# A change to a kernel

A Trainium2 kernel in raw Bass. Each change is traced through the code before it is run; then its result is given, and at the end why.

## The inputs

From the reference program:

~~~python
kernel_name = 'mk_flamingo_gated_d2_seqx_r8_46d71f'
~~~

The reference program's inputs, by name, type and shape:

~~~text
x: float32 [8, 100, 256]
ctx_512: float32 [8, 1444, 64]
g_xattn: float32 [2]
g_ffn: float32 [2]
L0_xattn_Wq: float32 [256, 256]
L0_xattn_Wkv_expand: float32 [512, 64]
L0_xattn_Wout: float32 [256, 256]
L0_ffn_router_w: float32 [8, 256]
L0_ffn_gate_up_proj: float32 [8, 256, 1024]
L0_ffn_down_proj: float32 [8, 512, 256]
L0_ffn_shared_gate_w: float32 [256, 512]
L0_ffn_shared_up_w: float32 [256, 512]
L0_ffn_shared_down_w: float32 [512, 256]
L1_xattn_Wq: float32 [2048, 256]
L1_xattn_w_kc_q: float32 [16, 128, 192]
L1_xattn_w_kc_kv: float32 [16, 128, 64]
L1_xattn_W_qr: float32 [16, 192, 64]
L1_xattn_W_kr: float32 [16, 64, 64]
L1_xattn_Wo: float32 [256, 2048]
L1_ffn_ln1_w: float32 [256]
L1_ffn_ln2_w: float32 [256]
L1_ffn_Wq: float32 [256, 4096]
L1_ffn_Wk: float32 [256, 512]
L1_ffn_Wv: float32 [256, 512]
L1_ffn_Wo: float32 [4096, 256]
L1_ffn_Wr: float32 [256, 32]
L1_ffn_expert_bias: float32 [32]
L1_ffn_Wg: float32 [32, 256, 128]
L1_ffn_Wu: float32 [32, 256, 128]
L1_ffn_Wd: float32 [32, 128, 256]
L1_ffn_Wsg: float32 [256, 128]
L1_ffn_Wsu: float32 [256, 128]
L1_ffn_Wsd: float32 [128, 256]
~~~

## The kernel

This version passes the check below. Parts that the changes do not touch are left out, as marked.

~~~python
import concourse.bass as bass
from concourse import mybir
from contextlib import ExitStack
fp32 = mybir.dt.float32
fp32r = mybir.dt.float32r
bf16 = mybir.dt.bfloat16
u32 = mybir.dt.uint32
ALU = mybir.AluOpType
ACT = mybir.ActivationFunctionType
AX = mybir.AxisListType
def flamingo(nc, a, out, scratch, sorted_x, sorted_y):
    P = 128
    B, S, D = a["ctx_T"].shape[0], a["rope_q"].shape[2], a["xT"].shape[0]
    T = B * S
# ... lines 15 to 17 left out
    SK, DC = a["ctx_T"].shape[2], a["ctx_T"].shape[1] // 2
    EPS = 1e-5
    MASKED = -1e30
    HPC = 8
# ... lines 22 to 30 left out
    KT = 12
    KP = -(-SK // KT)
    KL = SK - (KT - 1) * KP
    HQ = H1 * S
    MT = -(-HQ // P)
    SEG = [(0, 482), (482, 482), (964, SK - 964)]
    GC = 4 * S
# ... lines 38 to 42 left out
    U0 = B * NC
    SCALE0 = float(HD0) ** -0.5
    SCALE1 = float(P) ** -0.5
    ctx = ExitStack()
    with ctx:
        def sb(name, shape, dt=fp32, stack=ctx):
            return stack.enter_context(nc.sbuf_tensor(name, shape, dt))
# ... lines 50 to 57 left out
        identb = sb("identb", [P, P], bf16)
        mean_w = sb("mean_w", [P, P])
        causal = sb("causal", [S, S], bf16)
# ... lines 61 to 80 left out
        PS = ctx.enter_context(nc.psum_tensor("PS", [P, 8, 512], fp32))
# ... lines 82 to 92 left out
        att0 = dict(D=sb("d0", [S, 3, HPC, S], stack=st), P=sb("p0", [S, 2, HPC, S], stack=st),
                    T=sb("pt0", [S, 2, HPC, S], stack=st), mx=sb("mx0", [S, 2, HPC], stack=st),
# ... lines 95 to 148 left out
        qs = sb("qs", [P, B, H1, S], fp32r, stack=st)
        krt = sb("krt", [P, SK], stack=st)
        ksw1 = sb("ksw1", [P, SK], stack=st)
        kcosT = sb("kcosT", [P, SK], stack=st)
        ksinT = sb("ksinT", [P, SK], stack=st)
        kcosN = sb("kcosN", [KP, KT, DC], stack=st)
        ksinN = sb("ksinN", [KP, KT, DC], stack=st)
        kvn = sb("kvn", [KP, 2, KT, DC], stack=st)
        kvs = rstd[0:KP, 0:KT * DC].rearrange("p (t d) -> p t d", d=DC)
        st2 = ExitStack()
        wqhT = sb("wqhT", [P, 2, HI, NC, P], stack=st2)
        kcq = sb("kcq", [P, 2, HI, QB], stack=st2)
        wqrT = sb("wqrT", [DC, 2, HI, 2, QH], stack=st2)
        wkrT = sb("wkrT", [DC, 2, HI, 2, DC], stack=st2)
        wohT = sb("wohT", [P, 2, HI, D], stack=st2)
        kckv = sb("kckv", [P, 2, HI, DC], stack=st2)
        wp = sb("wp", [QH, H1, 2, P], stack=st2)
        ropeq = sb("ropeq", [QH, 4, S], stack=st2)
        qhk = sb("qhk", [P, 2, HALF], stack=st2)
        qlo = sb("qlo", [P, 2, HALF], fp32r, stack=st2)
        rp = sb("rp", [QH, 2, 4, HALF], stack=st2)
        rr = sb("rr", [QH, 2, 2, HALF], stack=st2)
# ... lines 171 to 181 stand in the diff
        nml = sb("nml", [MT, P], fp32r, stack=st3)
        accp = [t.rearrange("p (g n) -> p g n", g=2) for t in (xc[0:KP, 0], hT[0:KP, 1])]
        accd = xc[0:KP, 1].rearrange("p (g n) -> p g n", g=2)
        craw, crec, csum = sq[:, 0, 0:GC], sq[:, 0, GC:2 * GC], sq[:, 1, 0:GC]
        cx = hT[:, 0].rearrange("p (j s) -> p j s", s=S)
        st3.close()
        st.close()
        QRING = 10
# ... lines 190 to 193 left out
        st2 = ExitStack()
        kr = sb("kr", [P, G2, T], stack=st2)
        v2 = sb("v2", [S, B, G2 * P], stack=st2)
        wq2 = sb("wq2", [P, NC, HG * P], stack=st2)
        wo2 = sb("wo2", [P, HG, D], stack=st2)
        wqh = sb("wqh", [P, NC, HG * P], fp32r, stack=st2)
        wql = sb("wql", [P, NC, HG * P], fp32r, stack=st2)
        woh = sb("woh", [P, HG, D], fp32r, stack=st2)
        wol = sb("wol", [P, HG, D], fp32r, stack=st2)
        h1h = sb("h1h", [P, NC, T], fp32r, stack=st2)
        h1l = sb("h1l", [P, NC, T], fp32r, stack=st2)
        q2 = sb("q2", [P, QRING, HALF], stack=st2)
        qsw = sb("qsw", [P, 2, HALF], stack=st2)
        qt = sb("qt", [P, 2, HALF], stack=st2)
# ... lines 208 to 214 stand in the diff
        wk2 = sb("wk2", [P, NC, G2 * P], stack=st3)
        wv2 = sb("wv2", [P, NC, G2 * P], stack=st3)
        ksw = sb("ksw", [P, 4, HALF], stack=st3)
        tk = sb("tk", [P, 4, HALF], stack=st3)
        st3.close()
        st3 = ExitStack()
        o2h = sb("o2h", [P, 3, 4, HB, S], fp32r, stack=st3)
        o2l = sb("o2l", [P, 3, 4, HB, S], fp32r, stack=st3)
        st3.close()
        st2.close()
# ... lines 225 to 240 left out
        ROOTS = ("n0", "n1", "n2", "n3", "r0", "r1")
# ... lines 242 to 244 left out
        at = {k: sem(f"att_{k}") for k in ATT}
# ... lines 246 to 257 left out
        xb = {k: sem(f"xb_{k}") for k in ("tab", "ldt", "ldn", "rot", "nrot", "z", "one", "kth", "kl", "q2", "fill", "free",
                                          "nmx", "nmh", "qm", "s", "ex", "ap", "ad", "pv", "raw", "sums", "inv", "cx")}
        fs = {k: sem(f"f_{k}") for k in ("ldk", "k", "kw", "kc", "ka", "v", "ve",
                                         "ldq", "ldo", "q", "qw", "qc", "qs", "qa", "o", "oa")}
        XQ = 2 * H1
        fs.update(hs=xa["qh"], wqh=xa["qhi"], wql=xa["qlo"], woh=xa["qhe"], wol=xa["qst"], ol=xa["qb"])
# ... lines 264 to 268 left out
            eng.wait_ge(stage, turn * ENG)
        ST_N0, ST_PROJ0, ST_ATT0, ST_OUT0, ST_N1, ST_MOE0, ST_N2 = range(1, 8)
        NA = H1 // HI
        ST_XA, ST_XB = ST_N2 + 1, ST_N2 + 2
        ST_N3 = ST_XB + 1
        ST_F, ST_R1 = ST_N3 + 1, ST_N3 + 2
# ... lines 275 to 281 stand in the diff
        def slots_before_rows(b):
            return NU + 1 + (0 if b == 0 else NU + 1 + (b - 1) * (NU + 2))
        def slot_sums(i):
            p, late = (i + 1) // 2, i % 2 == 0
            first = NU + 1 + (0 if p == 0 else NU + 2 + (p - 1) * (NU + 4) - (0 if p < B else NU + 1))
            units = UNITS[KT + 5 if late else 7] if p + 1 < B else 0
            return first + units + (2 if late and p >= 1 else 0)
        def unit_columns(m):
            return slice(m * P, m * P + P) if m < MT - 1 else slice(HQ - P, HQ)
# ... lines 291 to 302 left out
        def half(h):
            return slice(h * HALF, (h + 1) * HALF)
        def toks(b):
            return slice(b * S, (b + 1) * S)
        @block.sync
        def _(sp):
# ... lines 309 to 315 left out
            sp.dma_start(graw[:, 0:2], a["g_xattn"].rearrange("(o n) -> o n", o=1).to_broadcast([P, 2])).then_inc(ld_small, 16)
            sp.dma_start(graw[:, 2:4], a["g_ffn"].rearrange("(o n) -> o n", o=1).to_broadcast([P, 2])).then_inc(ld_small, 16)
# ... lines 318 to 321 left out
            sp.dma_start(ebias[:], a["L1_ffn_expert_bias"].rearrange("(o n) -> o n", o=1).to_broadcast([S, E1])).then_inc(ld_small, 16)
# ... lines 323 to 325 left out
            sp.dma_start(sorted_x.rearrange("(n p) d -> p n d", p=P), zerof[:, None, :].to_broadcast([P, NT, D])).then_inc(ms0["zero"], 16)
# ... lines 327 to 348 left out
            for w, src in ((wsg, "L0_ffn_shared_gate_w"), (wsu, "L0_ffn_shared_up_w"), (wsd, "L0_ffn_shared_down_w")):
                sp.dma_start(w[:], a[src].rearrange("(c p) n -> p c n", p=P)).then_inc(ms0["wsh"], 16)
# ... lines 351 to 383 left out
            def load_turned(b):
                sp.dma_start(krt[:], a["ctx_T"][b]).then_inc(xb["ldt"], 16)
# ... lines 386 to 465 left out
        def _(pool):
# ... lines 467 to 483 left out
            pool.affine_select(out=ident[:], in_=ident[:], compare_op=ALU.not_equal, fill=1.0, base=0,
                               pattern=[[-1, P]], channel_multiplier=1).then_inc(made, 1)
            pool.affine_select(out=causal[:], in_=causal[:], compare_op=ALU.is_ge, fill=MASKED, base=0,
                               pattern=[[-1, S]], channel_multiplier=1).then_inc(made, 1)
            pool.affine_select(out=hmask[:], in_=hmask[:], compare_op=ALU.is_ge, fill=0.0, base=0,
                               pattern=[[-HD0, HPC]], channel_multiplier=1).then_inc(made, 1)
            pool.affine_select(out=below0[:], in_=below0[:], compare_op=ALU.is_ge, fill=0.0, base=-1,
                               pattern=[[1, E0], [-1, E0]], channel_multiplier=0).then_inc(made, 1)
            pool.affine_select(out=sooner[:], in_=sooner[:], compare_op=ALU.is_ge, fill=0.0, base=-1,
                               pattern=[[1, S]], channel_multiplier=-1).then_inc(made, 1)
            pool.wait_ge(made, 18)
            pool.affine_select(out=hmask[:], in_=hmask[:], compare_op=ALU.is_ge, fill=0.0, base=HD0 - 1,
                               pattern=[[HD0, HPC]], channel_multiplier=-1).then_inc(made, 1)
            pool.tensor_copy(identb[:], ident[:]).then_inc(made, 1)
            for t in range(ST_N0, ST_ATT0):
                end_stage(pool, t)
            def normalise(m, n0, u):
# ... lines 501 to 503 left out
                pool.tensor_tensor(m["P"][:, u % 2], m["D"][:, u % 3],
                                   m["sm"][:, u % 3, :, None].to_broadcast([S, HPC, S]), ALU.mult).then_inc(at["norm"], 1)
            def expand_keys(u):
# ... lines 507 to 509 left out
                pool.tensor_tensor(kx[:, u % 4], k0T[:, c, None, toks(b)].to_broadcast([P, HPC, S]),
                                   hmask[:, :, None].to_broadcast([P, HPC, S]), ALU.mult).then_inc(p0["kx"], 1)
# ... lines 512 to 531 left out
            def low_weights(m, ms, v, slot, first):
# ... lines 533 to 535 left out
                pool.tensor_tensor(m["wl"][:, slot], m["wf"][:, slot], m["wh"][:, slot].bitcast(fp32),
                                   ALU.subtract).then_inc(ms["wlo"], 1)
# ... lines 538 to 550 left out
            def rotate_turned(b, n):
                g, k = n // 3, n % 3
                cols = slice(SEG[g][0], SEG[g][0] + SEG[g][1])
                if k == 0:
# ... lines 555 to 557 left out
                    pool.tensor_tensor(ksw1[:, cols], ksw1[:, cols], ksinT[:, cols], ALU.mult).then_inc(xb["rot"], 1)
                elif k == 1:
                    pool.tensor_tensor(krt[:, cols], krt[:, cols], kcosT[:, cols], ALU.mult).then_inc(xb["rot"], 1)
                else:
                    pool.wait_ge(xb["rot"], 9 * b + 3 * g + 2)
                    pool.tensor_tensor(krt[:, cols], krt[:, cols], ksw1[:, cols], ALU.add).then_inc(xb["rot"], 1)
            def rotate_values(b, k):
                kv = kvn[:, b % 2]
                if k == 0:
                    pool.wait_ge(xb["tab"], 64)
                    pool.wait_ge(xb["ldn"], 32 * (b + 1))
                    pool.tensor_tensor(kvs, kvs, ksinN[:], ALU.mult).then_inc(xb["nrot"], 1)
                elif k == 1:
                    pool.tensor_tensor(kv, kv, kcosN[:], ALU.mult).then_inc(xb["nrot"], 1)
                else:
                    pool.wait_ge(xb["nrot"], 3 * b + 2)
                    pool.tensor_tensor(kv, kv, kvs, ALU.add).then_inc(xb["nrot"], 1)
            for u in range(2 * H1):
                pool.wait_ge(xa["rp"], 4 * u + 4)
                if u >= 2:
                    pool.wait_ge(xa["qp"], u - 1)
                pool.tensor_tensor(rr[:, u % 2, 0], rp[:, u % 2, 0], rp[:, u % 2, 1], ALU.subtract).then_inc(xa["rr"], 1)
                pool.tensor_tensor(rr[:, u % 2, 1], rp[:, u % 2, 2], rp[:, u % 2, 3], ALU.add).then_inc(xa["rr"], 1)
                if 7 <= u < 25 and u % 2:
                    rotate_turned(0, (u - 7) // 2)
                elif u in (25, 27, 29):
# ... lines 584 to 595 stand in the diff
                    return
                pool.wait_ge(xb["ex"], n + 1)
                acc = accp[i % 2]
                if t == 1:
                    if i >= 2:
                        pool.wait_ge(xb["ad"], 3 * i - 3)
                    pool.tensor_tensor(acc, prob[:, (n - 1) % RING], prob[:, n % RING], ALU.add).then_inc(xb["ap"], 1)
                else:
                    pool.wait_ge(xb["ap"], 8 * i + ADDS[t] - 1)
                    pool.tensor_tensor(acc, acc, prob[:, n % RING], ALU.add).then_inc(xb["ap"], 1)
            for n in range(9):
                rotate_turned(1, n)
            for b in range(B):
                turns = iter(range(9))
                for s in range(SP_):
                    add_probabilities(b, s)
                    if b + 1 < B and s in (7, 8):
                        for k in ((0, 1) if s == 7 else (2,)):
                            rotate_values(b + 1, k)
                    if b + 2 < B:
                        for _ in range({12: 2, 15: 2, 17: 1, 19: 2, 21: 1, 23: 1}.get(s, 0)):
                            rotate_turned(b + 2, next(turns))
            end_stage(pool, ST_XB)
            for t in range(ST_N3, ST_F):
                end_stage(pool, t)
            def add_queries(n):
                pool.wait_ge(fs["qs"], n + 1)
                q = q2[:, n % QRING]
                pool.tensor_tensor(q, q, qt[:, n % 2], ALU.add).then_inc(fs["qa"], 1)
            def normalise2(v):
                pool.wait_ge(at["rec"], U0 + v + 1)
                if v >= 2:
                    pool.wait_ge(at["t"], U0 + v - 1)
                pool.tensor_tensor(p2[:, v % 2], d2[:, v % 3], sm2[:, v % 3, :, None].to_broadcast([S, 4, S]),
                                   ALU.mult).then_inc(at["norm"], 1)
            def low_query_weights(m):
                v = slice(m % HG * P, (m % HG + 1) * P)
                pool.wait_ge(fs["wqh"], XQ + m + 1)
                pool.tensor_tensor(wql[:, :, v], wq2[:, :, v], wqh[:, :, v].bitcast(fp32), ALU.subtract).then_inc(fs["wql"], 1)
            def low_output_weights(m):
                pool.wait_ge(fs["woh"], XQ + m + 1)
                pool.tensor_tensor(wol[:, m % HG], wo2[:, m % HG], woh[:, m % HG].bitcast(fp32), ALU.subtract).then_inc(fs["wol"], 1)
# ... lines 638 to 663 left out
        def _(act):
# ... lines 665 to 667 left out
            def roots(t, src):
                r, w = 2 * ROOTS.index(t), int(t == "r0")
                for h in range(2):
# ... lines 671 to 676 left out
                    act.activation(nsd[:, w, h * HB:(h + 1) * HB], inp, ACT.Sqrt, bias=epsc[0:S, 0:1]).then_inc(ns["sd"], 1)
# ... lines 678 to 690 left out
            for c in range(NC):
                for h in range(2):
                    act.wait_ge(p0["q"], c * 2 + h + 1)
                    act.activation(q0T[:, c, half(h)], PS[:, c * 2 + h, 0:HALF], ACT.Copy).then_inc(p0["qe"], 1)
# ... lines 695 to 699 left out
            def exps(m, n0, u, scale):
                act.wait_ge(at["sub"], n0 + u + 1)
                act.activation(m["D"][:, u % 3], m["D"][:, u % 3], ACT.Exp, scale=scale).then_inc(at["exp"], 1)
            def keep_transposed(m, n0, u):
# ... lines 704 to 706 left out
                act.activation(m["T"][:, u % 2].rearrange("p (k h) s -> p k (h s)", k=2), PS[0:S, 4:6, 0:4 * S],
                               ACT.Copy).then_inc(at["pte"], 1)
            def keep0(u):
                act.wait_ge(at["pv"], u + 1)
                act.activation(o0T[:, u % NC, toks(u // NC)], PS[:, 6 + u % 2, 0:S], ACT.Copy).then_inc(at["pve"], 1)
# ... lines 712 to 725 left out
            for b in range(B):
                act.wait_ge(ro0["tt"], b // 2 + 1)
                act.activation(htok[:, b, :], PS[0:S, 4 + b // 2, (b % 2) * D:(b % 2 + 1) * D], ACT.Copy,
                               scale=sg0[:, b:b + 1]).then_inc(ro0["tok"], 1)
            def shared_gate(n, bank):
# ... lines 731 to 733 left out
                act.activation(ssg[:, n % 2], PS[:, bank, 0:HALF], ACT.Silu).then_inc(ms0["ssg"], 1)
            def keep_tokens(i):
# ... lines 736 to 738 left out
                act.activation(xsT[:, i % 2].rearrange("p c n -> p (c n)"), PS[:, 4 * (i % 2) + 3, 0:D], ACT.Copy).then_inc(ms0["xe"], 1)
# ... lines 740 to 744 left out
            def keep_hidden(i):
# ... lines 746 to 748 left out
                act.activation(actT[:, i % 2].rearrange("p j n -> p (j n)"), PS[:, 4 * (i % 2) + 2, 0:I0], ACT.Copy).then_inc(ms0["ae"], 1)
# ... lines 750 to 765 left out
            def high_weights(m, ms, v, slot, turn, first, each):
# ... lines 767 to 769 left out
                act.activation(m["wh"][:, slot], m["wf"][:, slot], ACT.Copy).then_inc(ms["whi"], 1)
# ... lines 771 to 775 left out
            def high_act(m, ms, n, k, first, ready="aw"):
# ... lines 777 to 779 left out
                act.activation(m["ah"][:, k % 4], m["act"][:, k % 4], ACT.Copy).then_inc(ms["ah"], 1)
# ... lines 781 to 793 left out
            def keep_fold(h):
                act.wait_ge(xa["f"], h + 1)
                half_ = slice(DC * (h % 8 // 4), DC * (h % 8 // 4) + DC)
                act.activation(wp[:, h].rearrange("p c n -> p (c n)"), PS[0:QH, 1, 0:2 * P], ACT.Copy).then_inc(xa["fe"], 1)
                act.activation(w2p[half_, 4 * (h // 8) + h % 4, :], PS[half_, 1, 2 * P:2 * P + D], ACT.Copy).then_inc(xa["fd"], 1)
            keep_fold(0)
            for s in range(2 * H1 + 3):
                if s % 2 == 1 and s // 2 + 1 < H1:
                    keep_fold(s // 2 + 1)
                if s < 2 * H1:
# ... lines 804 to 806 left out
                    act.activation(qhk[:, s % 2], PS[:, 0, 0:HALF], ACT.Copy).then_inc(xa["qhe"], 1)
                u = s - 3
                if u >= 0:
                    act.wait_ge(xa["qp"], u + 1)
                    dst = qs[:, (u % 2) * HB:(u % 2) * HB + HB, u // 2, :]
                    act.activation(dst[0:DC], PS[0:DC, 6 + u % 2, 0:HALF].rearrange("p (b s) -> p b s", s=S), ACT.Copy).then_inc(xa["qhi"], 1)
                    if u >= 2:
                        act.wait_ge(xa["qst"], u - 1)
                    act.activation(qlo[DC:P, u % 2], PS[DC:P, 6 + u % 2, 0:HALF], ACT.Copy).then_inc(xa["qlo"], 1)
            end_stage(act, ST_XA)
            def high_keys(b, g):
                cols = slice(SEG[g][0], SEG[g][0] + SEG[g][1])
                act.wait_ge(xb["rot"], 9 * b + 3 * g + 3)
                if b >= 2:
                    act.wait_ge(xb["s"], SP_ * (b - 1))
                act.activation(kth[:, b % 2, cols], krt[:, cols], ACT.Copy).then_inc(xb["kth"], 1)
# ... lines 823 to 832 stand in the diff
                if n >= RING:
                    m = n - RING
                    i, t = m // KT, m % KT
                    act.wait_ge(xb["pv"], m // 6 + 1)
                    if ADDS[t] is None:
                        act.wait_ge(xb["ad"], 3 * i + (2 if t == KT - 1 else 1))
                    else:
                        act.wait_ge(xb["ap"], 8 * i + ADDS[t])
                act.activation(prob[0:k, n % RING], PS[0:k, 2 * (n % 2):2 * (n % 2) + 2, 0:GC], ACT.Exp).then_inc(xb["ex"], 1)
            def keep_context(i):
# ... lines 843 to 845 left out
                act.activation(craw, PS[:, 7, 0:GC], ACT.Copy).then_inc(xb["raw"], 1)
            def keep_sums(i, k):
                act.wait_ge(xb["fill"], k + 1)
                if i >= 1:
                    act.wait_ge(xb["inv"], 4 * i)
                act.activation(csum, PS[:, 4 + k % 3, 0:GC], ACT.Copy).then_inc(xb["sums"], 1)
# ... lines 852 to 855 left out
            for b in range(B + 1):
                for s in range(SP_ if b < B else 8):
                    more = b + 1 < B
# ... lines 859 to 868 left out
                    if s == 2 and more:
# ... lines 870 to 878 left out
            for n in range(2 * G2):
# ... lines 880 to 882 left out
                for lo, hi in ((slice(0, H), slice(H, P)), (slice(H, P), slice(0, H))):
                    act.activation(ksw[lo, n % 4], PS[hi, n, 0:HALF], ACT.Copy).then_inc(fs["kw"], 1)
            for b in range(B):
                act.wait_ge(fs["v"], b + 1)
                act.activation(v2[:, b, :], PS[0:S, b, :], ACT.Copy).then_inc(fs["ve"], 1)
            def swap_queries(n):
                act.wait_ge(fs["q"], n + 1)
                if n >= 2:
                    act.wait_ge(fs["qs"], n - 1)
                bank = query_bank(n)
# ... lines 893 to 903 stand in the diff
                    act.wait_ge(at["pv"], U0 + v - 1)
                act.activation(pt2[:, v % 2], PS[0:S, 2, 0:4 * S], ACT.Copy).then_inc(at["pte"], 1)
            def keep_values2(v):
                x, k, b = unit2(v)
                y = 2 * x + k
                act.wait_ge(at["pv"], U0 + v + 1)
# ... lines 910 to 913 left out
                act.activation(o2h[:, y % 3, :, b % HB, :], PS[:, 3, 0:4 * S].rearrange("p (h s) -> p h s", s=S),
                               ACT.Copy).then_inc(at["pve"], 1)
            def high_query_weights(m):
                g, n = m // HG, m % HG
                v = slice(n * P, (n + 1) * P)
# ... lines 919 to 921 left out
                act.activation(wqh[:, :, v], wq2[:, :, v], ACT.Copy).then_inc(fs["wqh"], 1)
            def high_output_weights(m):
# ... lines 924 to 927 left out
                act.activation(woh[:, h], wo2[:, h], ACT.Copy).then_inc(fs["woh"], 1)
# ... lines 929 to 948 left out
            act.activation(moe1["hh"][:], h1[:], ACT.Copy).then_inc(ms1["hh"], 1)
            act.wait_ge(ms1["ld"][0], 48)
            act.activation(moe1["wh"][:, 0], moe1["wf"][:, 0], ACT.Copy).then_inc(ms1["whi"], 1)
            act.wait_ge(ro2["lg"], 1)
            act.activation(sc2[:], PS[0:S, 6, 0:B * E1].rearrange("p (b e) -> p b e", e=E1), ACT.Sigmoid).then_inc(ro2["sig"], 1)
            def keep_routing():
                for h in range(2):
                    act.wait_ge(ro2["t"], h + 1)
                    act.activation(rT2[:, half(h)], PS[0:E1, 4 + h, 0:HALF], ACT.Copy).then_inc(ro2["te"], 1)
# ... lines 958 to 968 left out
        def _(dve):
            def centre(t, src):
                for h in range(2):
                    dve.wait_ge(ns["mean"], 2 * ROOTS.index(t) + h + 1)
                    dve.tensor_tensor(xc[:, :, half(h)], src[:, :, half(h)],
                                      PS[:, h, None, 0:HALF].to_broadcast([P, NC, HALF]), ALU.subtract).then_inc(ns["xc"], 1)
# ... lines 975 to 979 left out
            def scale(t, src, dst, w=None):
                r, bank = 2 * ROOTS.index(t), 6 if t == "r0" else 4
# ... lines 982 to 1007 left out
            def shift(m, n0, u):
                banks = PS[0:S, 2 * (u % 2):2 * (u % 2) + 2, 0:4 * S].rearrange("p k (h s) -> p k h s", h=4)
                dve.wait_ge(at["s"], n0 + u + 1)
                dve.tensor_reduce(m["mx"][:, u % 2].rearrange("p (k h) -> p k h", k=2), banks, AX.X, ALU.max).then_inc(at["mx"], 1)
# ... lines 1012 to 1019 left out
                dve.tensor_reduce(m["mx"][:, u % 2], m["D"][:, u % 3], AX.X, ALU.add).then_inc(at["sum"], 1)
# ... lines 1021 to 1066 left out
            dve.tensor_reduce(off0[:], pre0[:], AX.X, ALU.add).then_inc(ro["x"], 1)
            dve.wait_ge(ro["x"], B + 5)
            dve.scalar_tensor_tensor(base0[:], off0[:, None, :].to_broadcast([S, B, E0]), float(P), rank, ALU.mult, ALU.add).then_inc(ro["x"], 1)
            dve.wait_ge(ro["x"], B + 6)
            dve.tensor_tensor(own0[:], base0[:], rt0[:], ALU.mult).then_inc(ro["x"], 1)
            dve.wait_ge(ro["x"], B + 7)
            dve.tensor_reduce(posf[:], own0[:], AX.X, ALU.add).then_inc(ro["x"], 1)
            dve.wait_ge(ro["x"], B + 8)
            dve.tensor_copy(pos[:], posf[:]).then_inc(ro["pos"], 1)
            dve.tensor_tensor(end0[:], off0[:], til0[:], ALU.add).then_inc(ro["x"], 1)
            dve.wait_ge(ro["x"], B + 9)
            dve.tensor_tensor(past0[:], end0[:, None, :].to_broadcast([S, NT, E0]), tiles0[:], ALU.is_le).then_inc(ro["x"], 1)
            dve.wait_ge(ro["x"], B + 10)
            dve.tensor_reduce(eidf[:], past0[:], AX.X, ALU.add).then_inc(ro["x"], 1)
            dve.wait_ge(ro["x"], B + 11)
            dve.tensor_scalar(eid[:], eidf[:], float(E0 - 1), None, ALU.min).then_inc(ro["eid"], 1)
            def shared_product(n, bank):
# ... lines 1084 to 1086 left out
                dve.tensor_tensor(sact[:, n % 4], ssg[:, n % 2], PS[:, bank, 0:HALF], ALU.mult).then_inc(ms0["sam"], 1)
            def tile_product(i):
# ... lines 1089 to 1091 left out
                dve.tensor_tensor(actt[:, i % 2], sgt[:, i % 2], PS[:, 4 * (i % 2) + 1, 0:I0], ALU.mult).then_inc(ms0["am"], 1)
# ... lines 1093 to 1097 left out
            def moe_residual(h, bank, ready, count):
                dve.wait_ge(ready, count)
                for c in range(NC):
                    dve.scalar_tensor_tensor(xT[:, c, half(h)], PS[:, bank + c, 0:HALF], gates[:, 2:3], xT[:, c, half(h)],
                                             ALU.mult, ALU.add).then_inc(ms0["res"], 1)
# ... lines 1103 to 1120 left out
            def product(m, ms, n, k, first, slot=None, q=None):
# ... lines 1122 to 1124 left out
                if slot is None:
                    dve.tensor_tensor(m["act"][:, k % 4], m["sg"][:, k % 2], PS[:, 2 * (k % 2) + 1, 0:HALF], ALU.mult).then_inc(ms["act"], 1)
                else:
                    dve.tensor_tensor(m["aw"][:, k % 2], m["sg"][:, k % 2], PS[:, 2 * (k % 2) + 1, 0:HALF], ALU.mult).then_inc(ms["act"], 1)
# ... lines 1129 to 1131 left out
                    dve.tensor_tensor(m["act"][:, k % 4], m["aw"][:, k % 2], m["wb"][:, slot, half(q)], ALU.mult).then_inc(ms["aw"], 1)
            def low_act(m, ms, n, k):
                dve.wait_ge(ms["ah"], n + 1)
                dve.tensor_tensor(m["al"][:, k % 4], m["act"][:, k % 4], m["ah"][:, k % 4].bitcast(fp32),
                                  ALU.subtract).then_inc(ms["al"], 1)
            def slices(m, ms, va, count, first, weighted, begin=0):
                for j in range(begin, count):
                    for q in range(2):
                        k = 2 * j + q
                        n = 2 * va + k
                        product(m, ms, n, k, first and k < 4, j % 4 if weighted else None, q)
                        if not (first and k == 0):
                            low_act(m, ms, n - 1, (k - 1) % 8)
            cosl, sinl, cosh, sinh = (ropeq[:, n, None, :].to_broadcast([QH, HB, S]) for n in range(4))
            dve.wait_ge(xa["rope"], 64)
            for u in range(2 * H1 + 2):
                if u < 2 * H1:
# ... lines 1149 to 1155 left out
                    dve.tensor_tensor(o[0], lo, cosl, ALU.mult).then_inc(xa["rp"], 1)
                    dve.tensor_tensor(o[1], hi, sinl, ALU.mult).then_inc(xa["rp"], 1)
                    dve.tensor_tensor(o[2], hi, cosh, ALU.mult).then_inc(xa["rp"], 1)
                    dve.tensor_tensor(o[3], lo, sinh, ALU.mult).then_inc(xa["rp"], 1)
                w = u - 2
                if w >= 0:
                    dve.wait_ge(xa["qlo"], w + 1)
                    dst = qs[:, (w % 2) * HB:(w % 2) * HB + HB, w // 2, :]
                    dve.tensor_tensor(dst[DC:P], PS[DC:P, 6 + w % 2, 0:HALF].rearrange("p (b s) -> p b s", s=S),
                                      qlo[DC:P, w % 2].bitcast(fp32).rearrange("p (b s) -> p b s", s=S),
                                      ALU.subtract).then_inc(xa["qst"], 1)
            end_stage(dve, ST_XA)
            slot, freed = iter(range(1 << 20)), iter(range(1, 1 << 20))
# ... lines 1169 to 1175 stand in the diff
                dve.wait_ge(xb["fill"], k + 1)
                dve.tensor_reduce(mx3[:, m, g:g + 1], PS[:, 4 + k % 3, 0:SEG[g][1]], AX.X, ALU.max).then_inc(xb["free"], 1)
                return next(freed)
            def negative_maxima(b, k):
                dve.wait_ge(xb["free"], k)
                dve.tensor_reduce(nmx[:], mx3[:], AX.X, ALU.max, negate=True).then_inc(xb["nmx"], 1)
            def maxima_rows(b):
                k = next(slot)
                dve.wait_ge(xb["fill"], k + 1)
                if b >= 1:
                    dve.wait_ge(xb["qm"], 64 * b)
                dve.tensor_copy(nmh[:], PS[0:MT, 4 + k % 3, 0:P]).then_inc(xb["nmh"], 1)
# ... lines 1188 to 1193 stand in the diff
                    dve.wait_ge(xb["ex"], n + 1)
                    dve.tensor_tensor(accd, prob[:, (n - 4) % RING], prob[:, n % RING], ALU.add).then_inc(xb["ad"], 1)
                elif s == 0:
                    n = i * KT + KT - 1
                    dve.wait_ge(xb["ex"], n + 1)
                    dve.wait_ge(xb["ad"], 3 * i + 1)
                    dve.tensor_tensor(accd[0:KL], accd[0:KL], prob[0:KL, n % RING], ALU.add).then_inc(xb["ad"], 1)
                else:
                    dve.wait_ge(xb["ap"], 8 * i + 8)
                    dve.wait_ge(xb["ad"], 3 * i + 2)
                    dve.tensor_tensor(accd, accd, accp[i % 2], ALU.add).then_inc(xb["ad"], 1)
# ... lines 1205 to 1207 left out
            def normalise_context(i):
                dve.wait_ge(xb["inv"], 4 * i + 4)
                dve.wait_ge(xb["raw"], i + 1)
                dve.tensor_tensor(cx[:, 4 * (i % 2):4 * (i % 2) + 4], craw.rearrange("p (j s) -> p j s", s=S),
                                  crec.rearrange("p (j s) -> p j s", s=S), ALU.mult).then_inc(xb["cx"], 1)
            def latent_residual(b):
                k = next(slot)
                dve.wait_ge(xb["fill"], k + 1)
                for c in range(NC):
                    dst = xT[:, c, toks(b)]
# ... lines 1218 to 1224 stand in the diff
                k = maximum(u)
            negative_maxima(0, k)
            maxima_rows(0)
            for b in range(B + 1):
                for s in range(SP_ if b < B else 15):
                    more = b + 1 < B
                    if s == 2 and more:
                        for g in range(3):
                            low_keys(b + 1, g)
                    if more:
                        for u in range(UNITS[s], UNITS[s + 1]):
# ... lines 1236 to 1240 left out
                    if s == 6 and b >= 1 or s == KT + 4:
                        next(slot)
# ... lines 1243 to 1248 left out
                    if s == 20 and more:
# ... lines 1250 to 1261 left out
            dve.tensor_tensor(nms[:, 0].rearrange("p (h b) -> p h b", h=2), PS[0:S, 2:4, 0:HB],
                              nrs[:, 0].rearrange("p (h b) -> p h b", h=2), ALU.mult).then_inc(ns["ms"], 1)
            dve.wait_ge(ns["ms"], 1)
            dve.tensor_tensor(nms[:, 1], nms[:, 0], nrs[:, 0], ALU.mult).then_inc(ns["ms"], 1)
# ... lines 1266 to 1270 left out
            cq, sn = (rope2[:, n, None, :].to_broadcast([P, HB, S]) for n in range(2))
            def split_inputs(h):
                dve.tensor_copy(h1h[:, :, half(h)], h1[:, :, half(h)]).then_inc(fs["hs"], 1)
                dve.wait_ge(fs["hs"], XQ + 2 * h + 1)
                dve.tensor_tensor(h1l[:, :, half(h)], h1[:, :, half(h)], h1h[:, :, half(h)].bitcast(fp32),
                                  ALU.subtract).then_inc(fs["hs"], 1)
            split_inputs(0)
            for n in range(2 * G2):
                k_ = kr[:, n // 2, half(n % 2)].rearrange("p (b s) -> p b s", s=S)
                w_, t_ = (t[:, n % 4].rearrange("p (b s) -> p b s", s=S) for t in (ksw, tk))
                dve.wait_ge(fs["kw"], 2 * n + 2)
                dve.tensor_tensor(t_, PS[:, n, 0:HALF].rearrange("p (b s) -> p b s", s=S), cq, ALU.mult).then_inc(fs["kc"], 1)
                dve.tensor_tensor(w_, w_, sn, ALU.mult).then_inc(fs["kc"], 1)
                dve.wait_ge(fs["kc"], 2 * n + 2)
                dve.tensor_tensor(k_, t_, w_, ALU.add).then_inc(fs["ka"], 1)
            split_inputs(1)
            def rotate_queries(n):
                dve.wait_ge(fs["qw"], 2 * n + 2)
                dve.tensor_tensor(q2[:, n % QRING].rearrange("p (b s) -> p b s", s=S),
                                  PS[:, query_bank(n), 0:HALF].rearrange("p (b s) -> p b s", s=S), cq, ALU.mult).then_inc(fs["qc"], 1)
                if n >= 2:
                    dve.wait_ge(fs["qa"], n - 1)
                dve.tensor_tensor(qt[:, n % 2].rearrange("p (b s) -> p b s", s=S), qsw[:, n % 2].rearrange("p (b s) -> p b s", s=S),
                                  sn, ALU.mult).then_inc(fs["qs"], 1)
# ... lines 1295 to 1308 stand in the diff
                r = R[:, c, half(x % 2)]
                dve.tensor_tensor(r, r, PS[:, 6 + c, 0:HALF], ALU.add).then_inc(fs["oa"], 1)
            for n in range(LEAD):
                rotate_queries(n)
            def low_values2(v):
                x, k, b = unit2(v)
                y = 2 * x + k
                dve.wait_ge(at["pve"], U0 + v + 1)
                dve.tensor_tensor(o2l[:, y % 3, :, b % HB, :], PS[:, 3, 0:4 * S].rearrange("p (h s) -> p h s", s=S),
                                  o2h[:, y % 3, :, b % HB, :].bitcast(fp32), ALU.subtract).then_inc(fs["ol"], 1)
# ... lines 1319 to 1333 left out
            dve.tensor_tensor(moe1["hl"][:], h1[:], moe1["hh"][:].bitcast(fp32), ALU.subtract).then_inc(ms1["hl"], 1)
            ro = ro2
            dve.wait_ge(ro["sig"], 1)
            dve.tensor_tensor(lg2[:], sc2[:], ebias[:, None, :].to_broadcast([S, B, E1]), ALU.add).then_inc(ro["lge"], 1)
# ... lines 1338 to 1346 left out
            dve.tensor_tensor(wf2[:], wf2[:], sc2[:], ALU.mult).then_inc(ro["x"], 1)
            dve.wait_ge(ro["x"], B + 2)
            dve.tensor_reduce(ws2[:], wf2[:], AX.X, ALU.add).then_inc(ro["x"], 1)
# ... lines 1350 to 1352 left out
            dve.tensor_tensor(wn2[:], wf2[:], wi2[:, :, None].to_broadcast([S, B, E1]), ALU.mult).then_inc(ro["wt"], 1)
# ... lines 1354 to 1361 left out
            for c in range(NC):
                for h in range(2):
                    n = 2 * c + h
                    dve.scalar_tensor_tensor(xT[:, c, half(h)], PS[:, 4 + n, 0:HALF], gates[:, 3:4], xT[:, c, half(h)],
                                             ALU.mult, ALU.add).then_inc(done, 1)
            end_stage(dve, ST_STORE)
        @block.tensor
        def _(pe):
# ... lines 1370 to 1372 left out
            def spread(t):
                r, w, bank = 2 * ROOTS.index(t), int(t == "r0"), 6 if t == "r0" else 4
# ... lines 1375 to 1422 left out
            def scores0(u):
# ... lines 1424 to 1427 left out
                for k in range(2):
                    bank = PS[0:S, 2 * (u % 2) + k, 0:4 * S]
# ... lines 1430 to 1658 left out
            end_stage(pe, ST_XA)
            held = []
            def next_slot(emptied_by):
                k = len(held)
                if k >= 3:
                    pe.wait_ge(*held[k - 3])
# ... lines 1665 to 1682 stand in the diff
                pe.transpose(PS[0:MT, k, 0:P], nmx[:], ident[:]).then_inc(xb["fill"], 1)
            def scores(b, s):
                n, hp, t = b * SP_ + s, s // KT, s % KT
# ... lines 1686 to 1699 stand in the diff
                if c % 4 == 0:
                    pe.wait_ge(xb["nrot"], 3 * (b + 1))
                if c % 2 == 0 and i >= 1:
                    pe.wait_ge(xb["raw"], i)
                pe.wait_ge(xb["ex"], 6 * c + 6)
                for n in range(6 * c, 6 * c + 6):
                    t = n % KT
                    for g in range(2):
                        last = mm(PS[g * DC:g * DC + DC, 7, 0:GC], kvn[0:key_rows(t), b % 2, t], prob[0:key_rows(t), n % RING, g],
                                  start=(t == 0), stop=(t == KT - 1))
# ... lines 1710 to 1715 stand in the diff
                last.then_inc(xb["fill"], 1)
            def project(b):
                k = next_slot((xb["free"], next(freed)))
                pe.wait_ge(xb["cx"], 2 * b + 2)
                for c in range(NC):
# ... lines 1721 to 1728 stand in the diff
                    n, more = b * SP_ + s, b + 1 < B
# ... lines 1730 to 1741 stand in the diff
                        probability_sums(2 * b)
                    if s == 14 and b >= 1:
                        project(b - 1)
            end_stage(pe, ST_XB)
            norm("n3", xT)
            spread("r0")
# ... lines 1748 to 1754 left out
            for b in range(B):
                pe.wait_ge(fs["kc"], 2 * b + 1)
                for c in range(NC):
                    last = mm(PS[0:S, b, :], h1[:, c, toks(b)], wv2[:, c, :], start=(c == 0), stop=(c == NC - 1))
                last.then_inc(fs["v"], 1)
            def queries2(n):
# ... lines 1761 to 1770 left out
                v = slice(m * P, (m + 1) * P)
# ... lines 1772 to 1776 left out
            def scores2(v):
                x, k, b = unit2(v)
                if v == 0:
                    pe.wait_ge(fs["ve"], B)
                if v % HG == 0:
                    pe.wait_ge(fs["ka"], x + 1)
                if v % 4 == 0:
# ... lines 1784 to 1792 stand in the diff
                if v >= 1:
                    pe.wait_ge(at["pte"], U0 + v)
                for j in range(4):
                    last_ = pe.transpose(PS[0:S, 2, j * S:(j + 1) * S], p2[:, v % 2, j, :], ident[0:S, 0:S])
                last_.then_inc(at["t"], 1)
            def values2(v):
                x, k, b = unit2(v)
                pe.wait_ge(at["pte"], U0 + v + 1)
# ... lines 1801 to 1803 left out
            def outputs2(x, j):
# ... lines 1805 to 1814 left out
                for i in range(2):
                    h = 4 * k + j % 2 * 2 + i
                    y, v = (2 * x + k) % 3, slice(c * P, (c + 1) * P)
# ... lines 1818 to 1856 left out
def kernel(**inputs):
# ... lines 1858 to 1864 left out
    B, S, D = inputs["x"].shape
    SK, DC = inputs["ctx_512"].shape[1:]
    KT = 12
    KP = -(-SK // KT)
    QB = inputs["L1_xattn_w_kc_q"].shape[2]
    H1, P = inputs["L1_xattn_w_kc_q"].shape[0:2]
# ... lines 1871 to 1912 left out
    rows = (B * S // P + inputs["L0_ffn_gate_up_proj"].shape[0]) * P
# ... lines 1914 to 1917 left out
~~~

## The check

Each version is built for the chip and then run in the instruction-level simulator with its race detector on. The run must end, and the outputs must be finite and agree with the reference within bounds. A version can fail by a data race, a semaphore race, a deadlock, NaN or inf, wrong values, a read of memory that it has not written, or a refusal by the build. The simulator fills memory that was never written with NaN and refuses most reads of bytes that still belong to an earlier tile.

## Change 1, to the kernel above

~~~diff
--- before.py
+++ after.py
@@ -171,11 +171,10 @@
         st2.close()
         st3 = ExitStack()
         kth = sb("kth", [P, 2, SK], fp32r, stack=st3)
-        kl2 = sb("kl2", [DC + 2, 2, SK], fp32r, stack=st3)
-        qm2 = sb("qm2", [DC + 2, 2, HQ], fp32r, stack=st3)
+        kl2 = sb("kl2", [P, 2, SK], fp32r, stack=st3)
+        qm2 = sb("qm2", [P, 2, HQ], fp32r, stack=st3)
         prob = sb("prob", [KP, RING, 2, GC], stack=st3)
         ones = sb("ones", [KP, DC], stack=st3)
-        keep = sb("keep", [DC + 2, 1], stack=st3)
         mx3 = sb("mx3", [P, MT, 3], stack=st3)
         nmx = sb("nmx", [P, MT], stack=st3)
         nmh = sb("nmh", [MT, P], fp32r, stack=st3)
@@ -208,7 +207,7 @@
         d2 = sb("d2", [S, 3, 4, S], stack=st2)
         p2 = sb("p2", [S, 2, 4, S], stack=st2)
         pt2 = sb("pt2", [S, 2, 4 * S], stack=st2)
-        nmx2 = sb("nmx2", [S, 3, 4], stack=st2)
+        mx2 = sb("mx2", [S, 2, 4], stack=st2)
         su2 = sb("su2", [S, 3, 4], stack=st2)
         sm2 = sb("sm2", [S, 3, 4], stack=st2)
         st3 = ExitStack()
@@ -275,7 +274,7 @@
         ST_MOE1, ST_STORE = ST_R1 + 1, ST_R1 + 2
         SP_ = 2 * KT
         NU = 3 * MT
-        UNITS = (0, 0, 0, 0, 2, 4, 6, 8, 11, 14, 16, 18, 21, 24, 27, 30, 31, 33, 36, 39, 39, 39, 39, 39, 39)
+        UNITS = (0, 0, 0, 0, 2, 4, 6, 8, 10, 14, 16, 18, 20, 23, 25, 29, 31, 33, 36, 39, 39, 39, 39, 39, 39)
         ADDS = (1, 1, 2, None, 3, 4, 5, None, 6, 7, 8, None)
         def key_rows(t):
             return KP if t < KT - 1 else KL
@@ -584,12 +583,6 @@
                     rotate_values(0, (u - 25) // 2)
             end_stage(pool, ST_XA)
             pool.memset(ones[:], 1.0).then_inc(xb["z"], 1)
-            pool.wait_ge(xb["z"], 1)
-            pool.memset(keep[:], 1.0).then_inc(xb["z"], 1)
-            pool.wait_ge(xb["z"], 2)
-            pool.affine_select(out=keep[:], in_=keep[:], compare_op=ALU.is_ge, fill=0.0, base=DC - 1,
-                               pattern=[[0, 1]], channel_multiplier=-1).then_inc(xb["z"], 1)
-            pool.wait_ge(xb["z"], 3)
             def add_probabilities(b, s):
                 n, t, i = b * SP_ + s, s % KT, b * 2 + s // KT
                 if t == 0 or ADDS[t] is None:
@@ -823,10 +816,9 @@
             def high_queries(b):
                 if b >= 2:
                     act.wait_ge(xb["s"], SP_ * (b - 1))
-                if b == 0:
-                    act.wait_ge(xb["z"], 3)
-                act.activation(qm2[:, b % 2], qs[0:DC + 2, b].rearrange("p h s -> p (h s)"), ACT.Copy,
-                               scale=keep[:, 0:1]).then_inc(xb["q2"], 1)
+                src = qs[0:DC, b].rearrange("p h s -> p (h s)")
+                act.activation(qm2[0:DC, b % 2], src, ACT.Copy).then_inc(xb["q2"], 1)
+                act.activation(qm2[DC:P, b % 2], src, ACT.Copy).then_inc(xb["q2"], 1)
             def probabilities(b, s):
                 n, k = b * SP_ + s, key_rows(s % KT)
                 act.wait_ge(xb["s"], n + 1)
@@ -893,11 +885,8 @@
                 act.activation(qsw[0:H, n % 2], PS[H:P, bank, 0:HALF], ACT.Copy).then_inc(fs["qw"], 1)
                 act.activation(qsw[H:P, n % 2], PS[0:H, bank, 0:HALF], ACT.Copy).then_inc(fs["qw"], 1)
             def exps2(v):
-                act.wait_ge(at["mx"], U0 + v + 1)
-                for j in range(4):
-                    last = act.activation(d2[:, v % 3, j], d2[:, v % 3, j], ACT.Exp, bias=nmx2[:, v % 3, j:j + 1],
-                                          accum_out=su2[:, v % 3, j:j + 1])
-                last.then_inc(at["exp"], 1)
+                act.wait_ge(at["sub"], U0 + v + 1)
+                act.activation(d2[:, v % 3], d2[:, v % 3], ACT.Exp, scale=SCALE1).then_inc(at["exp"], 1)
             def keep_turned2(v):
                 act.wait_ge(at["t"], U0 + v + 1)
                 if v >= 2:
@@ -1169,7 +1158,7 @@
             def low_keys(b, g):
                 cols = slice(SEG[g][0], SEG[g][0] + SEG[g][1])
                 dve.wait_ge(xb["kth"], 3 * b + g + 1)
-                dve.tensor_tensor(kl2[0:DC, b % 2, cols], krt[0:DC, cols], kth[0:DC, b % 2, cols].bitcast(fp32),
+                dve.tensor_tensor(kl2[:, b % 2, cols], krt[:, cols], kth[:, b % 2, cols].bitcast(fp32),
                                   ALU.subtract).then_inc(xb["kl"], 1)
             def maximum(u):
                 k, g, m = next(slot), u // MT, u % MT
@@ -1188,6 +1177,7 @@
                 dve.wait_ge(xb["nmh"], b + 1)
                 dve.tensor_tensor(nml[:], PS[0:MT, 4 + k % 3, 0:P], nmh[:].bitcast(fp32), ALU.subtract).then_inc(xb["free"], 1)
                 next(freed)
+                dve.memset(kl2[DC:DC + 2, b % 2].bitcast(fp32), 1.0).then_inc(xb["one"], 1)
             def add_probabilities(i, s):
                 if s == 8:
                     n = i * KT + 7
@@ -1218,7 +1208,6 @@
                     last = dve.scalar_tensor_tensor(dst, PS[:, 4 + k % 3, c * S:(c + 1) * S], gates[:, 1:2], dst, ALU.mult, ALU.add)
                 last.then_inc(xb["free"], 1)
                 next(freed)
-            dve.memset(kl2[DC:DC + 2].bitcast(fp32), 1.0).then_inc(xb["one"], 1)
             for g in range(3):
                 low_keys(0, g)
             for u in range(NU):
@@ -1295,14 +1284,16 @@
             def shift2(v):
                 bank = PS[0:S, v % 2, 0:4 * S].rearrange("p (h s) -> p h s", s=S)
                 dve.wait_ge(at["s"], U0 + v + 1)
+                dve.tensor_reduce(mx2[:, v % 2], bank, AX.X, ALU.max).then_inc(at["mx"], 1)
+                dve.wait_ge(at["mx"], U0 + v + 1)
                 if v >= 3:
                     dve.wait_ge(at["norm"], U0 + v - 2)
-                dve.scalar_tensor_tensor(d2[:, v % 3], bank, SCALE1, causal[:, None, :].to_broadcast([S, 4, S]),
-                                         ALU.mult, ALU.add).then_inc(at["sub"], 1)
-                dve.wait_ge(at["sub"], U0 + v + 1)
-                dve.tensor_reduce(nmx2[:, v % 3], d2[:, v % 3], AX.X, ALU.max, negate=True).then_inc(at["mx"], 1)
+                dve.tensor_tensor(d2[:, v % 3], bank, mx2[:, v % 2, :, None].to_broadcast([S, 4, S]),
+                                  ALU.subtract).then_inc(at["sub"], 1)
             def inverse_sum2(v):
                 dve.wait_ge(at["exp"], U0 + v + 1)
+                dve.tensor_reduce(su2[:, v % 3], d2[:, v % 3], AX.X, ALU.add).then_inc(at["sum"], 1)
+                dve.wait_ge(at["sum"], U0 + v + 1)
                 dve.reciprocal(sm2[:, v % 3], su2[:, v % 3]).then_inc(at["rec"], 1)
             def add_outputs(x, c):
                 dve.wait_ge(fs["o"], 3 * x + c + 2)
@@ -1665,18 +1656,26 @@
                 held.append(emptied_by)
                 return 4 + k % 3
             freed = iter(range(1, 1 << 20))
-            def queries_keys(b, u):
-                g, m = u // MT, u % MT
-                cols, keys = unit_columns(m), slice(SEG[g][0], SEG[g][0] + SEG[g][1])
-                if m == 0:
-                    pe.wait_ge(xb["kth"], 3 * b + g + 1)
-                    pe.wait_ge(xb["kl"], 3 * b + g + 1)
-                if u == 0:
-                    pe.wait_ge(xb["one"], 1)
-                    pe.wait_ge(xb["q2"], b + 1)
-                bank = PS[:, next_slot((xb["free"], next(freed))), 0:SEG[g][1]]
-                mm(bank, qs[:, b].rearrange("p h s -> p (h s)")[:, cols], kth[:, b % 2, keys], start=True, stop=False)
-                mm(bank, qm2[:, b % 2, cols], kl2[:, b % 2, keys], start=False, stop=True).then_inc(xb["fill"], 1)
+            def queries_keys(b, units):
+                banks = []
+                for u in units:
+                    g, m = u // MT, u % MT
+                    cols, keys = unit_columns(m), slice(SEG[g][0], SEG[g][0] + SEG[g][1])
+                    if m == 0:
+                        pe.wait_ge(xb["kth"], 3 * b + g + 1)
+                        pe.wait_ge(xb["kl"], 3 * b + g + 1)
+                    if u == 0:
+                        pe.wait_ge(xb["q2"], 2 * b + 2)
+                    banks.append(PS[:, next_slot((xb["free"], next(freed))), 0:SEG[g][1]])
+                    mm(banks[-1], qs[:, b].rearrange("p h s -> p (h s)")[:, cols], kth[:, b % 2, keys], start=True, stop=False)
+                for i, u in enumerate(units):
+                    g, m = u // MT, u % MT
+                    cols, keys = unit_columns(m), slice(SEG[g][0], SEG[g][0] + SEG[g][1])
+                    rows = slice(DC * i, DC * i + DC)
+                    mm(banks[i], qm2[rows, b % 2, cols], kl2[rows, b % 2, keys], start=False, stop=True).then_inc(xb["fill"], 1)
+            def unit_pairs(b, first, end):
+                for u in range(first, end, 2):
+                    queries_keys(b, range(u, min(u + 2, end)))
             def maxima_turned(b):
                 k = next_slot((xb["free"], next(freed)))
                 pe.wait_ge(xb["nmx"], b + 1)
@@ -1686,14 +1685,15 @@
                 keys = slice(t * KP, t * KP + key_rows(t))
                 if s == 0:
                     pe.wait_ge(xb["qm"], 64 * (b + 1))
+                    pe.wait_ge(xb["one"], b + 1)
                 if n >= 2:
                     pe.wait_ge(xb["ex"], n - 1)
                 for g in range(2):
                     mm(PS[0:key_rows(t), 2 * (n % 2) + g, 0:GC], kth[:, b % 2, keys],
                        qs[:, b, 8 * hp + 4 * g:8 * hp + 4 * g + 4].rearrange("p h s -> p (h s)"), start=True, stop=False)
                 for g in range(2):
-                    last = mm(PS[0:key_rows(t), 2 * (n % 2) + g, 0:GC], kl2[:, b % 2, keys],
-                              qm2[:, b % 2, (2 * hp + g) * GC:(2 * hp + g + 1) * GC], start=False, stop=True)
+                    last = mm(PS[0:key_rows(t), 2 * (n % 2) + g, 0:GC], kl2[0:DC + 2, b % 2, keys],
+                              qm2[0:DC + 2, b % 2, (2 * hp + g) * GC:(2 * hp + g + 1) * GC], start=False, stop=True)
                 last.then_inc(xb["s"], 1)
             def values(c):
                 b, i = c // 4, c // 2
@@ -1710,6 +1710,8 @@
                 last.then_inc(xb["pv"], 1)
             def probability_sums(i):
                 k = next_slot((xb["sums"], i + 1))
+                if i == 0:
+                    pe.wait_ge(xb["z"], 1)
                 pe.wait_ge(xb["ad"], 3 * i + 3)
                 for g in range(2):
                     last = mm(PS[g * DC:g * DC + DC, k, 0:GC], ones[:], accd[:, g], start=True, stop=True)
@@ -1721,8 +1723,7 @@
                     for p in range(H1 // 2):
                         last = mm(PS[:, k, c * S:(c + 1) * S], w2p[:, p, c * P:(c + 1) * P], cx[:, p], start=(p == 0), stop=(p == H1 // 2 - 1))
                 last.then_inc(xb["fill"], 1)
-            for u in range(NU):
-                queries_keys(0, u)
+            unit_pairs(0, 0, NU)
             maxima_turned(0)
             for b in range(B + 1):
                 for s in range(SP_ if b < B else 15):
@@ -1730,12 +1731,14 @@
                     if b < B:
                         scores(b, s)
                     if more:
-                        for u in range(UNITS[s], UNITS[s + 1]):
-                            queries_keys(b + 1, u)
+                        behind = 2 if s in (8, 14) else 0
+                        unit_pairs(b + 1, UNITS[s], UNITS[s + 1] - behind)
                     if s == 20 and more:
                         maxima_turned(b + 1)
                     if s % 6 == 2 and 8 <= n < B * SP_ + 3:
                         values((n - 8) // 6)
+                    if more and behind:
+                        unit_pairs(b + 1, UNITS[s + 1] - behind, UNITS[s + 1])
                     if s == 6 and b >= 1:
                         probability_sums(2 * b - 1)
                     if s == KT + 4:
@@ -1784,9 +1787,11 @@
                     pe.wait_ge(fs["qa"], v + 4)
                 if v >= 2:
                     pe.wait_ge(at["sub"], U0 + v - 1)
+                mm(PS[0:S, v % 2, 0:4 * S].rearrange("p (h s) -> p h s", s=S), identb[0:S, 0:S],
+                   causal[:, None, :].to_broadcast([S, 4, S]), start=True, stop=False)
                 for j in range(4):
                     last_ = mm(PS[0:S, v % 2, j * S:(j + 1) * S], q2[:, (HG * x + 4 * k + j) % QRING, b % HB * S:(b % HB + 1) * S],
-                               kr[:, x // 2, toks(b)], start=True, stop=True)
+                               kr[:, x // 2, toks(b)], start=False, stop=(j == 3))
                 last_.then_inc(at["s"], 1)
             def turn2(v):
                 pe.wait_ge(at["norm"], U0 + v + 1)
~~~

### Trace

1. The diff, in order.
 - `kl2`, `qm2` widen to P partitions; `keep` goes.
 - `nmx2` becomes `mx2` [S,2,4].
 - `UNITS` changes.
 - Pool loses the `keep` work and `z` counts 2 and 3.
 - `high_queries` writes two halves of `qm2`, two `q2` increments.
 - `exps2` waits on `sub`, one scaled exp, no accumulator.
 - `low_keys` covers all partitions.
 - The memset of ones moves into `maxima_rows`, once per batch.
 - `shift2` and `inverse_sum2` use max, subtract and a DVE sum.
 - `queries_keys` takes pairs on row tiles; `scores` waits `one >= b+1`; `probability_sums(0)` waits `z`.
 - Two unit groups issue after `values`; `scores2` adds the mask by matmul.

2. Space and names. A tile with fewer partitions still reserves its bytes on all 128, so `kl2` and `qm2` cost the same per partition; `keep` frees bytes and `mx2` is smaller than `nmx2`. Every printed use of `keep` and `nmx2` is removed.

3. Does a pair compute the same product? `qs[0:DC]` holds the high query and `qs[DC:P]` the low remainder from `qst`, so `qs` against `kth` gives qh·kh + ql·kh provided the lower half of `krt` repeats the keys; `DC = shape[1] // 2` and the existing product rely on that. `low_keys` then makes kl in both halves, and `qm2` holds qh in both. Rows 0:64 or 64:128 each give qh·kl. The old term at rows 64 and 65 was zero. The values agree.

4. Row tiles. For u = 0, 1 the banks are 4 and 5: full matmuls into 4 and 5, then rows 0:64 into 4 and rows 64:128 into 5. The PSUM page of the Trainium skill forbids different row tiles writing one bank and quadrant together. The two tiles have different banks, and each full matmul shares rows with the tile that follows it into its bank. A lone last unit (u = 38) uses rows 0:64 only. No collision.

5. Does the memset of ones destroy low keys still needed? `maxima_rows(b)` waits for the `fill` of `maxima_turned(b)`, issued after all 39 units of batch b. The TensorE page of the Trainium skill says matmuls complete in program order, so all reads of `kl2[DC:P, b % 2]` are done. The DVE write by `low_keys(b)` is also ordered, because the units waited on `kl >= 3b+3`. `scores(b,0)` waits `one >= b+1`, and reads rows 0:66 only. `scores(b-1)` reads the other slot.

6. Reuse at b = 2. `low_keys(2,g)` waits `kth >= 7+g`; `high_keys(2,g)` waited `s >= 24`, all of batch 0's scores. Those waited on `one >= 1`, so the old memset and its readers precede the new write. `high_queries(2)` waits the same `s >= 24`, and batch 0's scores waited on `qm >= 64`, so the DMA into rows 64 and 65 is finished too.

7. Could the DMA of the maxima into `qm2` meet the second-half copy or the paired reads? The DMA lines are left out. Its sources `nmh` and `nml` exist only after `fill` of `maxima_turned`, which follows every unit; units began after `q2 >= 2b+2`. With two increments per batch, b = 0 needs 2 and b = 1 needs 4. The order closes transitively.

8. Slot order. DVE walks `slot` in PE's order: units of step s, then sums or projection. At s = 8, `UNITS[8]` = 10 and `UNITS[9]` = 14: PE does 10–11, `values`, 12–13; no other slot intervenes. At s = 14: 25–26, `values`, 27–28, then `project`. `slot_sums` reads `UNITS[7]` = 8 and `UNITS[17]` = 33, both unchanged. The table ends at 39 = NU.

9. Deadlock by pairing? A pair takes slots k and k+1 before filling k; it needs k-3 and k-2 emptied. Both were filled earlier, so three slots suffice. The delayed pair makes DVE at s = 8 wait for `values(4b)`, which needs `ex >= 24b+6` (`scores` already required 24b+7), `nrot >= 3(b+1)` (rotated in the previous batch) and `raw >= 2b`. The last comes from `keep_context(2b-1)`, whose values were issued at step 2; its placement on ACT is left out, but its printed product feeds only from earlier PE work. At s = 14 c is odd and needs `ex >= 24b+12`, already passed. No printed cycle.

10. Is `ones` covered without `keep`? `z` reaches 1 after its memset, and the first sums call is i = 0 at s = 16, which waits `z >= 1`; later calls follow on PE.

11. Operand legality. `qm2[DC:P]` from partitions 0:64 on ACT starts at quadrants 64 and 0; ACT has one tensor input here, so no two-input quadrant rule applies. `kl2[DC:DC+2]` starts at 64. `low_keys` inputs both start at 0.

12. Mask by matmul. `identb.T @ causal` with `start=True` overwrites all 4S columns and sets their bits; the four score products with `start=False` each add on their own columns. Only j = 3 sets stop; the PSUM page says the last flag has no effect. `causal` was read at this point before the change, and `identb` shares its permanent stack. The bank is freed by `sub >= U0+v-1`, before the new first matmul.

13. Is softmax equal? Unscaled score plus -1e30, minus max, then `Exp` with `SCALE1`: identical after normalisation, and masked entries give zero. `mx2` is two deep: v = 2 rewrites slot 0 after `s >= U0+3`, and PE's scores 2 waited `sub >= U0+1`, the last reader. `sub(v)` waits `mx >= U0+v+1`.

14. Sums. `su2[v % 3]` is written after `exp` and read after `sum >= U0+v+1`; `at["sum"]` advances once per unit in the earlier attention, as `mx` does, giving base U0. At v = 3, DVE's wait `norm >= U0+1` covers the readers of `d2` and `sm2` slot 0, and the reciprocal that fed them.

15. Weighing. No fault was found. The riskiest access is the ones memset into rows that pairs read; the `fill` wait in `maxima_rows` closes it. Residual risk lies in unprinted ACT and DVE positions around the delayed units. Forecast: passes.

Verdict before the run: it passes the check (chance of passing: 82 in 100).

### Result

The version passed the check. It also gave the right result on a Trainium2 chip.

## Why change 1 passed

A near version failed with a data race:

~~~text
RaceCondition: Serialization hazard (Pool instruction with Q7 core 4 writing SBUF partitions 64-79 then Pool instruction with Q7 core 0 writing SBUF partitions 64-79): the earlier instruction is Pool instruction #176 and engine Pool is only synchronized with Pool instructions through #175 when the current instruction issues; two Q7 cores both reading, or both writing, the same 16 SBUF partitions at the same time can corrupt data and hang the Pool engine (seen on trn2 hardware). Make the Pool engine wait for the earlier instruction's completion before it issues the current one.
Earlier instruction:
[cut]
~~~

From that version to this one:

~~~diff
--- before.py
+++ after.py
@@ -584,7 +584,4 @@
             end_stage(pool, ST_XA)
             pool.memset(ones[:], 1.0).then_inc(xb["z"], 1)
-            def ones_rows(b):
-                pool.wait_ge(xb["nmx"], b + 1)
-                pool.memset(kl2[DC:DC + 2, b % 2].bitcast(fp32), 1.0).then_inc(xb["one"], 1)
             def add_probabilities(b, s):
                 n, t, i = b * SP_ + s, s % KT, b * 2 + s // KT
@@ -602,11 +599,8 @@
             for n in range(9):
                 rotate_turned(1, n)
-            ones_rows(0)
             for b in range(B):
                 turns = iter(range(9))
                 for s in range(SP_):
                     add_probabilities(b, s)
-                    if b + 1 < B and s == 20:
-                        ones_rows(b + 1)
                     if b + 1 < B and s in (7, 8):
                         for k in ((0, 1) if s == 7 else (2,)):
@@ -1184,4 +1178,5 @@
                 dve.tensor_tensor(nml[:], PS[0:MT, 4 + k % 3, 0:P], nmh[:].bitcast(fp32), ALU.subtract).then_inc(xb["free"], 1)
                 next(freed)
+                dve.memset(kl2[DC:DC + 2, b % 2].bitcast(fp32), 1.0).then_inc(xb["one"], 1)
             def add_probabilities(i, s):
                 if s == 8:
~~~

The easiest place to break was the ones memset on `kl2[DC:DC+2, b % 2]`, because it now runs once per batch and must land after the units have read the low keys there. In this version it is `dve.memset(...)` in `maxima_rows`, behind `dve.wait_ge(xb["fill"], k + 1)`. That fill comes from `maxima_turned`, which PE issues after every unit of the batch.

The engine matters as well. The near version issued the same write from Pool, in `ones_rows`. Its operand starts at partition 64, so Q7 core 0 serves 64 onward, while core 4 serves 64-79 of an instruction that starts at 0. The message gives the rule: Pool must wait for the earlier instruction's completion. `pool.wait_ge(xb["nmx"], b + 1)` follows batch `b`'s maxima and leaves Pool synchronised only through #175.

Instruction #176 is likely the `krt` add that ends `rotate_turned(1, 8)`, since `ones_rows(0)` came straight after that loop; the message does not name it. The add waits `rot >= 17`, which covers its two predecessors but not itself.

DVE is not made of Q7 cores, and the change removes the Pool memset. The kernel before the change also wrote these ones from DVE.

The trace in hindsight. The forecast was right. Step 5 decided it: the fill of `maxima_turned` follows all 39 units, so the memset cannot overwrite low keys still being read. Step 11 noted that `kl2[DC:DC+2]` "starts at 64" but did not ask what that start would mean on Pool, which is the hazard of the near version; the passing version does not have it, as its memset is on DVE. Steps 7 and 9 rested on left-out lines, the DMA of the maxima into `qm2` and the placement of `keep_context`. The pass settles for the simulator that no race or deadlock arose there.

To carry over. When a small write at a start partition other than 0 is placed on Pool, check that Pool waits for the completion of its preceding instruction on those partitions, since the Q7 cores are counted from each operand's start; a wait on another engine's semaphore may not cover it.
